# A change to a kernel

A Trainium2 kernel in raw Bass for eight cores. Each change is traced through the code before it is run; then its result is given, and at the end why.

## The inputs

The reference program's inputs, by name, type and shape, before any split over the cores:

~~~text
L0_attn_x: float32 [2, 2048, 256]
L0_attn_Wq: float32 [256, 256]
L0_attn_bq: float32 [256]
L0_attn_Wk: float32 [256, 256]
L0_attn_bk: float32 [256]
L0_attn_Wv: float32 [256, 256]
L0_attn_bv: float32 [256]
L0_attn_Wo: float32 [256, 256]
L0_attn_bo: float32 [256]
L0_attn_W_cross: float32 [16, 16, 16]
L0_attn_shift_weights: float32 [16, 8]
L0_attn_gate: float32 [16]
L0_ffn_w1_w: float32 [1024, 256]
L0_ffn_w1_s: float32 [1024]
L0_ffn_w2_w: float32 [1024, 256]
L0_ffn_w2_s: float32 [1024]
L0_ffn_h1_w: float32 [1024, 1024]
L0_ffn_h1_s: float32 [1024]
L0_ffn_h2_w: float32 [1024, 1024]
L0_ffn_h2_s: float32 [1024]
L0_ffn_w3_w: float32 [256, 1024]
L0_ffn_w3_s: float32 [256]
L0_c: float32 [2, 256]
L0_wmod: float32 [256, 1536]
L1_attn_w_in: float32 [256, 768]
L1_attn_b_in: float32 [768]
L1_attn_sf_w: float32 [768, 3]
L1_attn_sf_b: float32 [768]
L1_attn_f_w1: float32 [3, 64]
L1_attn_f_b1: float32 [64]
L1_attn_freq1: float32 [64]
L1_attn_f_w2: float32 [64, 64]
L1_attn_f_b2: float32 [64]
L1_attn_freq2: float32 [64]
L1_attn_f_w3: float32 [64, 64]
L1_attn_f_b3: float32 [64]
L1_attn_freq3: float32 [64]
L1_attn_f_wout: float32 [64, 256]
L1_attn_filt_bias: float32 [256]
L1_attn_w_out: float32 [256, 256]
L1_attn_b_out: float32 [256]
L1_ffn_wqkv: float32 [2, 256, 1536]
L1_ffn_q_scale: float32 [2, 64]
L1_ffn_k_scale: float32 [2, 64]
L1_ffn_wo: float32 [2, 512, 256]
L1_ffn_ln_g: float32 [2, 256]
L1_ffn_ln_b: float32 [2, 256]
L1_ffn_w1: float32 [2, 256, 1364]
L1_ffn_b1: float32 [2, 1364]
L1_ffn_w2: float32 [2, 682, 256]
L1_ffn_b2: float32 [2, 256]
L1_c: float32 [2, 256]
L1_wmod: float32 [256, 1536]
~~~

## The kernel

This version passes the check below. Parts that the changes do not touch are left out, as marked.

~~~python
import itertools
from contextlib import ExitStack
import numpy as np
import concourse.bass as bass
from concourse import mybir
from concourse.alu_op_type import AluOpType as ALU
F32 = mybir.dt.float32
F32R = mybir.dt.float32r
BF16 = mybir.dt.bfloat16
ACT = mybir.ActivationFunctionType
AX_X = mybir.AxisListType.X
CORES = 8
NB = 2
SPLIT = CORES // NB
P = 128
D = 256
DC = D // P
S = 2048
NT = 1024
# ... lines 20 to 26 left out
ENDS = [sum(ROWS[:k + 1]) for k in range(SPLIT)]
# ... lines 28 to 33 left out
FO = 64
UC = 3 * D // P
OW = 48
STRIDE = 3
SPAN = STRIDE * P
LAGS = -(-(NT + OW - 1) // SPAN)
NI = (S - LOC0) // OW
# ... lines 41 to 44 left out
QUADS = 4
MOVES = OW + STRIDE - 1
NX = STRIDE * (P - 1) + MOVES
# ... lines 48 to 62 left out
HALF = P // 2
SA, CA, GA, SB_, CB, GB = range(6)
class Tiles:
    def __init__(self, start, w, n):
        self.start, self.w, self.n = start, w, n
    def at(self, u):
        return slice(self.start + u * self.w, self.start + (u + 1) * self.w)
ALL = Tiles(0, 512, 4)
# ... lines 71 to 74 left out
def wait(eng, sem, count):
    if count > 0:
        eng.wait_ge(sem, count)
class Core:
    def __init__(self, nc, stack, io):
        self.nc, self.io, self.stack = nc, io, stack
        sb = lambda n, sh, d=F32: stack.enter_context(nc.sbuf_tensor(n, sh, d))
        self.X = sb("X", [P, DC, S])
        self.ones = sb("ones", [P, P])
        self.ident = sb("ident", [P, P])
        self.lower = sb("lower", [P, P], BF16)
        self.lower2 = sb("lower2", [P, 2, P], BF16)
        self.above2 = sb("above2", [P, 2, P], BF16)
        self.below2 = sb("below2", [P, 2, P], BF16)
        self.mask = sb("mask", [P, 2, P], BF16)
        self.eps = sb("eps", [P, 1])
        self.mod = sb("mod", [P, 2, 6, DC])
        self.cs = sb("cs", [P, DC, 2])
        self.PS = stack.enter_context(nc.psum_tensor("PS", [P, 8, 512], F32))
        self.written = self.sem("written")
        dram = lambda n, sh, d=F32: nc.dram_tensor(n, sh, d, kind="Internal").ap()
        self.qk_parts = dram("qk_parts", [2, 2, D, S])
        self.o_dram = dram("o_dram", [NH0, HD0 + 1, S])
        self.recip_dram = dram("recip_dram", [NH0, S])
        self.kpad = dram("kpad", [D, KW])
        self.y_dram = dram("y_dram", [D, S - LOC0])
    def sem(self, name):
        return self.nc.alloc_semaphore(name=name)
class Weights:
    def __init__(self, core, stack, tag, arrays):
        self.loaded = core.sem(tag + "loaded")
        self.buf, self.moves = {}, []
        for name, shape, sources in arrays:
            buf = stack.enter_context(core.nc.sbuf_tensor(tag + name, shape, F32))
            self.buf[name] = buf
            self.moves += [(buf[index], src) for index, src in sources]
        self.all = 16 * len(self.moves)
    def start(self, sp):
        for dst, src in self.moves:
            sp.dma_start(dst, src).then_inc(self.loaded, 16)
# ... lines 115 to 120 left out
    for at in cols:
# ... lines 122 to 126 left out
def setup(core, H, weights, wm, wm_in):
    nc, io, mod, PS = core.nc, core.io, core.mod, core.PS
    c_in, x_in = core.sem("su_c_in"), core.sem("su_x_in")
    filled, picked = core.sem("su_filled"), core.sem("su_picked")
    c_act, mod_ps, mod_sb, scaled = (core.sem("su_" + n) for n in ("c_act", "mod_ps", "mod_sb", "scaled"))
    cs = core.cs
    net_in, decay_in, zeroed, net_ps, arg_s, sin_s, tap_ps, taps_s, spread_s, kpad_out = (
        core.sem("ft_" + n) for n in "net_in decay_in zeroed net_ps arg sin tap_ps taps spread kpad_out".split())
# ... lines 135 to 137 left out
    with ExitStack() as st:
        sb = lambda n, s, d=F32: st.enter_context(nc.sbuf_tensor(n, s, d))
        cT = sb("cT", [P, DC, 2])
        first = sb("ft_first", [3, NT + FO])
# ... lines 142 to 147 left out
        spread = sb("ft_spread", [P, DC, NX, LAGS])
# ... lines 149 to 151 left out
        with nc.Block() as block:
# ... lines 153 to 166 left out
            def _(pool):
# ... lines 168 to 175 left out
                nc.gpsimd.memset(core.mask[:], 0.0).then_inc(filled, 1)
                pool.wait_ge(filled, 1)
# ... lines 178 to 186 left out
                for tile in range(2):
                    rows = slice(HALF * tile, HALF * (tile + 1))
# ... lines 189 to 199 left out
            def _(act):
                act.dma_start(first[:], io["f_first"]).then_inc(net_in, 16)
# ... lines 202 to 206 left out
                def lay_out(c):
# ... lines 208 to 212 left out
                    act.dma_start(core.kpad[c * P:(c + 1) * P], spread[:, c].rearrange("p x l -> p (x l)")).then_inc(kpad_out, 16)
# ... lines 214 to 229 left out
            def _(pe):
# ... lines 231 to 247 left out
                pe.wait_ge(filled, 1)
# ... lines 249 to 312 left out
class Norm:
    def __init__(self, core, st, tag, n, T, src, dst, scale, bias, ring=4):
        self.core, self.n, self.T, self.src, self.dst, self.scale, self.bias, self.ring = core, n, T, src, dst, scale, bias, ring
        self.mean, self.centred, self.squared, self.var, self.logged, self.rstd, self.normed, self.done = (
            core.sem(f"{tag}_{x}") for x in ("mean", "centred", "squared", "var", "logged", "rstd", "normed", "done"))
        sb = lambda name, sh: st.enter_context(core.nc.sbuf_tensor(f"{tag}_{name}", sh, F32))
        self.xc = [sb(f"xc{k}", [P, DC, T]) for k in range(4)]
        self.sq = [sb(f"sq{k}", [P, DC, T]) for k in range(2)]
        self.ln = [sb(f"ln{k}", [P, T]) for k in range(2)]
        self.rs = [sb(f"rs{k}", [P, T]) for k in range(2)]
# ... lines 323 to 337 left out
    def centre(self, dve, u):
        dve.wait_ge(self.mean, u + 1)
        wait(dve, self.done, u - 3)
# ... lines 341 to 343 left out
    def scale_shift(self, dve, u):
# ... lines 345 to 352 left out
        op.then_inc(self.done, 1)
# ... lines 354 to 364 left out
def layernorm(core, tag, n, T, src, dst, scale, bias, ahead, sync_work=None, pool_work=None, vector_work=None):
    nc = core.nc
    LAG = 2
    with ExitStack() as st:
        norm = Norm(core, st, tag, n, T, src, dst, scale, bias)
        with nc.Block() as block:
# ... lines 371 to 392 left out
            def _(dve):
                pipeline(lambda u: norm.centre(dve, u), lambda u: norm.scale_shift(dve, u))
                if vector_work:
                    dve.wait_ge(norm.done, n)
# ... lines 397 to 401 left out
def cut(nc, eng, hi, lo, x, sem, count):
    nc.vector.tensor_copy(hi, x).then_inc(sem, 1)
    eng.wait_ge(sem, count + 1)
    return nc.vector.tensor_tensor(lo, x, hi.bitcast(F32), ALU.subtract).then_inc(sem, 1)
# ... lines 406 to 412 left out
HD0 = D // NH0
HPC = P // HD0
MS0 = HD0 // 2
NBLK = S // P
QBLK0 = WIN0 // P
T0 = ALL.w
TB = T0 // P
N_PARTS = 2
HI, LO = range(N_PARTS)
PAD_ROW = 3 * HD0
STK = PAD_ROW + 1
AUG = STK + N_PARTS
RING = 4
NPT = 3
PAIRS = NBLK // 2
assert AUG <= HALF
def attn0_project_weights(core, st):
    io = core.io
    square = [P, DC, D]
    return Weights(core, st, "a0p_", [
        ("wq", square, [(WHOLE, by_chunk(io["wq"]))]), ("wk", square, [(WHOLE, by_chunk(io["wkT"]))]),
        ("wv", square, [(WHOLE, by_chunk(io["wvT"]))]),
# ... lines 435 to 441 stand in the diff
        core.sem("a0p_" + n) for n in names.split())
    parts_out = [core.sem(f"a0p_parts_out{b}") for b in range(2)]
    h_hi, h_lo, w_hi, w_lo = (core.sem("a0p_" + n) for n in "h_hi h_lo w_hi w_lo".split())
    QW, KW_, VW = range(3)
    KI, VI, MI, QI = range(4)
    ITEMS = [(u, x) for u in range(ALL.n) for x in ((KI, VI, MI, QI) if u == 0 else (KI, VI, QI))]
    AT = {item: n for n, item in enumerate(ITEMS)}
# ... lines 449 to 451 left out
    with ExitStack() as st:
        sb = lambda n, sh, d=F32: st.enter_context(nc.sbuf_tensor("a0p_" + n, sh, d))
        wq, wk, wv, bq, bk, gate, wc, wm = (W.buf[n] for n in "wq wk wv bq bk gate wc wm".split())
# ... lines 455 to 458 left out
        Hh, Hl = ([sb(f"H_{x}{b}", [P, DC, T0], F32R) for b in range(2)] for x in ("hi", "lo"))
        Wh, Wl = (sb(f"w_{x}", [P, 3, DC, D], F32R) for x in ("hi", "lo"))
        parts = [sb(f"parts{b}", [P, 2, N_PARTS, DC, T0], F32R) for b in range(2)]
        with nc.Block() as block:
            @block.sync
            def _(sp):
                sp.dma_start(pad[:], io["pad_keys"]).then_inc(pad_in, 16)
                for u in range(ALL.n):
                    for w, x in ((1, KI), (0, QI)):
                        sp.wait_ge(bank_read, AT[u, x] + 1)
# ... lines 469 to 476 stand in the diff
                nc.gpsimd.memset(one_rows[:].bitcast(F32), 1.0).then_inc(filled, 1)
                pool.wait_ge(filled, 2)
            @block.scalar
            def _(act):
                def cut_tile(u):
                    wait(act, bank_full, AT[u - 2, QI] + 1 if u >= 2 else 0)
                    nc.scalar.copy(Hh[u % 2][:], H[:, :, ALL.at(u)]).then_inc(h_hi, 1)
                cut_tile(0)
                act.wait_ge(W.loaded, W.all)
                for k, w in ((KW_, wk), (VW, wv)):
                    nc.scalar.copy(Wh[:, k], w[:]).then_inc(w_hi, 1)
                nc.scalar.activation(g[:], gate[:], ACT.Sigmoid).then_inc(sig, 1)
                act.wait_ge(pad_in, 16)
                nc.scalar.copy(pad_row[:], pad[:]).then_inc(pad_cut, 1)
                for n, (u, x) in enumerate(ITEMS):
                    b = u % 2
                    if x == KI:
                        if u + 1 < ALL.n:
                            cut_tile(u + 1)
                        act.wait_ge(bank_full, n + 1)
                        wait(act, parts_out[b], 64 * (u // 2))
# ... lines 498 to 500 left out
                    elif x == MI:
                        act.wait_ge(bank_full, n + 1)
                        nc.scalar.copy(Wh[:, QW], bank((u, x), 0).rearrange("p (k o) -> p k o", k=DC)).then_inc(w_hi, 1)
# ... lines 504 to 510 left out
                act.wait_ge(pad_cut, 1)
            @block.vector
            def _(dve):
                def cut_tile(u):
                    dve.wait_ge(h_hi, u + 1)
                    nc.vector.tensor_tensor(Hl[u % 2][:], H[:, :, ALL.at(u)], Hh[u % 2][:].bitcast(F32), ALU.subtract).then_inc(h_lo, 1)
# ... lines 517 to 526 left out
                nc.vector.tensor_scalar(A[:], A[:], float(HD0) ** -0.5, None, ALU.mult).then_inc(mixed, 1)
                dve.wait_ge(filled, 1)
                for n, (u, x) in enumerate(ITEMS):
# ... lines 530 to 538 left out
                    elif x == VI:
                        dve.wait_ge(bank_full, n + 1)
                        for j in range(2):
                            dst = VV[:, u * TB + 2 * j:u * TB + 2 * j + 2, :, 0:HD0]
# ... lines 543 to 557 left out
            def _(pe):
                for n, (u, x) in enumerate(ITEMS):
# ... lines 560 to 575 left out
                    elif x == VI:
                        for j in range(TB):
                            mm = products(nc, bank((u, x), j // 2)[:, (j % 2) * D:(j % 2 + 1) * D],
                                          [(h(k, chunk(j)), w(VW, k, WHOLE)) for k in range(DC)])
                    else:
                        if x == QI and u == 0:
                            pe.wait_ge(bank_read, AT[0, MI] + 1)
# ... lines 583 to 596 stand in the diff
    OB, SB, P1B = 0, 1, 5
    P1_RING = 3
    SUMS_AT = 0, 1
    def width(q, j, half):
        return P * max(0, min(4 * j + 3, (q - half) // 2) - 4 * j + 1)
    def halves(q, j):
        return sorted((half for half in range(2) if width(q, j, half)), key=lambda half: is_diag(q, j, half))
    def is_diag(q, j, half):
        return q % 2 == half and q // 8 == j
    def first_query(m, qc):
        return max(2 * m * P, qc * T0, QBLK0 * P)
    def is_diag2(m, qc):
        return m >= QBLK0 // 2 and first_query(m, qc) == 2 * m * P
    def s_width(m, qc, half):
        return (qc + 1) * T0 - first_query(m, qc) - P * half * is_diag2(m, qc)
    def first_block(g, kt):
        return next(i for i in range(NBLK // 4 + 1) if 4 * i + g >= max(kt, QBLK0))
    S2 = [(h, m, qc) for h in range(NH0) for m in range(PAIRS) for qc in range(4) if (qc + 1) * T0 > 2 * m * P]
    S2_AT = {key: x for x, key in enumerate(S2)}
    def order():
# ... lines 617 to 622 left out
        first = [(h, q, j, half) for h in range(NH0) for q in range(QBLK0, NBLK) for j in range(q // 8 + 1) for half in halves(q, j)]
        second = [(*s, half) for s in S2 for half in range(2)]
        third = [(h, kt) for h in range(NH0) for kt in range(NBLK)]
        at, tile, dve, act = 0.0, [0.0, 0.0], 0.0, 0.0
# ... lines 627 to 629 left out
        while n1 < len(first) or n2 < len(second) or n3 < len(third) or turns:
# ... lines 631 to 679 left out
            elif what == "s":
# ... lines 681 to 693 left out
        return out
    ORDER = order()
    P1 = [key for what, key in ORDER if what in "pt"]
    P1_AT = {key: slot for slot, key in enumerate(P1)}
    tile_of = lambda key: 0 if len(key) == 1 else key[3]
    P1_DONE = {key: sum(tile_of(k) == tile_of(key) for k in P1[:slot + 1]) for slot, key in enumerate(P1)}
# ... lines 700 to 707 stand in the diff
        neg = [sb(f"neg{b}", [P, NBLK]) for b in range(2)]
        coarse = [sb(f"coarse{b}", [P, NBLK], BF16) for b in range(2)]
        mparts = [sb(f"mparts{b}", [P, P // NBLK, NBLK]) for b in range(2)]
# ... lines 711 to 735 stand in the diff
                    sp.wait_ge(m_sb, h + 1)
# ... lines 737 to 748 stand in the diff
                        maxima(h + 1)
# ... lines 750 to 756 stand in the diff
                        dst = core.o_dram[h].rearrange("f (i g c) -> g f i c", g=4, c=P)[g]
                        src = O[h % 2][32 * g:32 * g + HD0 + 1, :].rearrange("f (i c) -> f i c", c=P)
                        sp.dma_start(dst[:, i0:], src[:, i0:]).then_inc(o_out[h % 2], 16)
                for b in range(2):
                    sp.wait_ge(o_out[b], N_OUT * NH0 // 2)
            @block.gpsimd
            def _(pool):
                def unpack(h):
                    wait(pool, pv_done, PAIRS * (h - RING + 1))
                    nc.gpsimd.tensor_copy(VU[h % RING][:], VV[:, :, h, :]).then_inc(vu, 1)
                def split(h):
# ... lines 768 to 773 left out
                    nc.gpsimd.tensor_copy(mparts[b][:, HI], coarse[b][:]).then_inc(part_s, 1)
                    nc.gpsimd.tensor_tensor(mparts[b][:, LO], neg[b][:], coarse[b][:], ALU.subtract).then_inc(part_s, 1)
                for h in range(RING):
# ... lines 777 to 782 left out
            def _(dve):
# ... lines 784 to 788 left out
                for slot, key in enumerate(P1):
                    h, ps = key[0], PS[:, P1B + slot % P1_RING]
                    dve.wait_ge(p1_ps[tile_of(key)], P1_DONE[key])
                    if len(key) == 1:
# ... lines 793 to 797 left out
                    h, q, j, half = key
                    nc.vector.tensor_reduce(mx[h % 2][:, q, 2 * j + half:2 * j + half + 1], ps[:, 0:width(q, j, half)],
                                            AX_X, ALU.max).then_inc(p1_read, 1)
                    if q == NBLK - 1 and j == 1 and half == halves(q, j)[-1]:
                        dve.wait_ge(p1_read, slot + 1)
                        wait(dve, part_s, 2 * (h - 1))
                        nc.vector.tensor_reduce(neg[h % 2][:], mx[h % 2][:], AX_X, ALU.max, negate=True).then_inc(neg_s, 1)
# ... lines 805 to 812 stand in the diff
                    wait(act, o_out[h % 2], N_OUT * (h // 2))
                    nc.scalar.copy(O[h % 2][:], PS[:, OB]).then_inc(o_sb, 1)
                for x, (h, m, qc) in enumerate(S2):
                    for half in range(2):
                        act.wait_ge(s_ps[half], x + 1)
                    wait(act, pv_done, PAIRS * h + m - NPT + 1)
                    lo, at, pt = first_query(m, qc), SB + 2 * (x % 2), PT[(PAIRS * h + m) % NPT]
                    if is_diag2(m, qc):
                        nc.scalar.activation(pt[:, 0, lo:(qc + 1) * T0], PS[:, at, lo - qc * T0:T0], ACT.Exp)
                        lo += P
                        nc.scalar.activation(pt[:, 1, lo:(qc + 1) * T0], PS[:, at + 1, lo - qc * T0:T0], ACT.Exp).then_inc(exp_done, 1)
                    else:
                        nc.scalar.activation(pt[:, :, lo:(qc + 1) * T0], PS[:, at:at + 2, lo - qc * T0:T0], ACT.Exp).then_inc(exp_done, 1)
                    if h and (m, qc) == SUMS_AT:
                        sums(h - 1)
                sums(NH0 - 1)
            @block.tensor
            def _(pe):
                tile = lambda half, k: slice(HALF * half, HALF * half + k)
                def pass1(h, q, j, half):
# ... lines 833 to 840 stand in the diff
                        for part in range(2):
                            nc.tensor.matmul(ps[:, w - P:w], core.lower2[tile(half, HALF), part], core.above2[tile(half, HALF), part],
                                             start=(part == 0), stop=True, skip_group_check=True)
                    nc.tensor.matmul(ps[:, 0:w], QS[h % RING][tile(half, STK), q * P:(q + 1) * P],
                                     KS[h % RING][tile(half, STK), j * T0:j * T0 + w],
                                     start=not diag, stop=True, skip_group_check=diag).then_inc(p1_ps[half], 1)
                def turn(h):
# ... lines 848 to 852 left out
                def pass2(h, m, qc, half):
# ... lines 854 to 858 left out
                    lo = (qc + 1) * T0 - s_width(m, qc, half)
                    ps = PS[:, SB + 2 * (x % 2) + half, lo - qc * T0:T0]
# ... lines 861 to 886 left out
def attn0_out(core, wm, wm_in):
    nc, io, PS, X = core.nc, core.io, core.PS, core.X
    T = WINDOW.w
    w_in, sums_in, recip, recip_out, gbo_s, o_ready, o_ps, o_sb, x_done = (
        core.sem("a0o_" + n) for n in "w_in sums_in recip recip_out gbo normed o_ps o_sb x_done".split())
    tile_in = [core.sem(f"a0o_tile_in{b}") for b in range(2)]
    mod_ps, mod_sb, gate_parts, mod_done = (core.sem("a0o_" + n) for n in "mod_ps mod_sb gate_parts mod_done".split())
    mod, MOD = core.mod, 4
    rows = P // NH0
    pieces = lambda ap: ap[:, WIN0:S].rearrange("h (a t) -> h a t", a=rows)
    with ExitStack() as st:
        sb = lambda n, sh, d=F32: st.enter_context(nc.sbuf_tensor("a0o_" + n, sh, d))
# ... lines 899 to 905 left out
        with nc.Block() as block:
            @block.sync
            def _(sp):
                sp.dma_start(sums[:], pieces(core.o_dram[:, HD0])).then_inc(sums_in, 16)
# ... lines 910 to 992 left out
class Chunk:
    def __init__(self, half, layer, o, n_k, n_out, source):
        self.half, self.layer, self.o, self.n_k, self.n_out, self.source = half, layer, o, n_k, n_out, source
# ... lines 996 to 998 left out
class FfnBuffers:
    def __init__(self, core, st):
        io = core.io
        sb = lambda n, sh, d=F32: st.enter_context(core.nc.sbuf_tensor("f0_" + n, sh, d))
        self.raw = [sb(f"raw{k}", [P, FC, P]) for k in range(RAW)]
        self.hi = [sb(f"w_hi{k}", [P, FC, P], F32R) for k in range(CUT)]
        self.lo = [sb(f"w_lo{k}", [P, FC, P], F32R) for k in range(CUT)]
        self.raw_in = [core.sem(f"f0_raw_in{k}") for k in range(RAW)]
        self.scales = {n: sb(n, [P, k]) for n, k in (("s1", FC), ("s2", FC), ("sh1", FC), ("sh2", FC), ("s3", DC))}
        self.chunks = []
        for half in range(HALVES):
            for layer, n, n_k, n_out in ((PAIR_, FC, 2 * DC, 2), (H1, FC, FC, 1), (H2, FC, FC, 1), (W3, DC, FC, 1)):
                source = {PAIR_: io["w12"], H1: io["h1"], H2: io["h2"], W3: io["w3"]}[layer]
                self.chunks += [Chunk(half, layer, o, n_k, n_out, source[o]) for o in range(n)]
    def load(self, sp, m):
        c = self.chunks[m]
        sp.dma_start(self.raw[m % RAW][:, 0:c.n_k], c.source).then_inc(self.raw_in[m % RAW], 16)
# ... lines 1016 to 1018 left out
def ffn0(core, H, W):
# ... lines 1020 to 1022 left out
    scales_in, scales, w_cut, x_cut, pair_ps, tanh_s, half_s, gate_s, d_ps, gelu_s, w3_ps, x_done, done_s = (
        core.sem("f0_" + n) for n in
# ... lines 1025 to 1028 left out
    for half in range(HALVES):
# ... lines 1030 to 1033 left out
    before = {PAIR_: ("H", DC), H1: (PAIR_, FC), H2: (H1, FC), W3: (H2, FC)}
# ... lines 1035 to 1045 left out
    with ExitStack() as st:
        sb = lambda n, sh, d=F32: st.enter_context(nc.sbuf_tensor("f0_" + n, sh, d))
# ... lines 1048 to 1058 left out
        with nc.Block() as block:
            @block.sync
            def _(sp):
                for n, name in (("s1", "w1s"), ("s2", "w2s"), ("sh1", "h1s"), ("sh2", "h2s"), ("s3", "w3s")):
                    sp.dma_start(W.scales[n][:], io[name]).then_inc(scales_in, 16)
# ... lines 1064 to 1067 left out
            def _(pe):
                def product(out, m, c, t, k0, n_k, done):
# ... lines 1070 to 1078 left out
                    return mm.then_inc(done, 1)
# ... lines 1080 to 1098 left out
            def _(act):
                nc.scalar.preload_act_table_set("gelu_and_others")
                act.wait_ge(scales, 1)
                for c in chunks:
                    for t in range(TPH):
# ... lines 1104 to 1108 left out
                        elif c.layer != W3:
# ... lines 1110 to 1113 left out
                            sh = sh1 if c.layer == H1 else sh2
                            nc.scalar.activation(tmp[p % TMP][:], PS[:, DENSE_BANK + i % 4, 0:T], ACT.Gelu, scale=sh[:, c.o:c.o + 1]).then_inc(gelu_s, 1)
            @block.vector
            def _(dve):
# ... lines 1118 to 1122 left out
                def cut_weights(m):
# ... lines 1124 to 1126 left out
                    dve.wait_ge(W.raw_in[m % RAW], 16 * (m // RAW + 1))
# ... lines 1128 to 1167 left out
    at = WINDOW.at(u)
    return slice(at.start - KEEP0, at.stop - KEEP0)
def kept(u):
    at = WINDOW.at(u)
# ... lines 1172 to 1174 left out
class Strips:
    def __init__(self, core, st):
        self.core = core
        self.n = D // STRIP
        self.buf = [st.enter_context(core.nc.sbuf_tensor(f"strip{k}", [P, STRIP, MOVES, LAGS], F32)) for k in range(STRIPS)]
        self.loaded = [core.sem(f"strip_in{k}") for k in range(STRIPS)]
    def load(self, sp, g):
        src = bass.AP(self.core.kpad.tensor, g * STRIP * KW, [[STRIDE * LAGS, P], [KW, STRIP], [1, MOVES * LAGS]])
        sp.dma_start(self.buf[g % STRIPS][:].rearrange("p c n l -> p c (n l)"), src).then_inc(self.loaded[g % STRIPS], 16)
# ... lines 1184 to 1189 left out
def conv_inputs(core, H, VB, X0, R, W, strips):
    nc, io, PS = core.nc, core.io, core.PS
    T = WINDOW.w
    zeroed, pj_ps, pj_sb, edge_s, tap_s, uc_s, v_s, tr_ps, rr_s, rr2_s, hist = (
        core.sem("ci_" + n) for n in "zeroed pj_ps pj_sb edge tap uc v tr_ps rr rr2 hist".split())
    chunks = [(2, 3, 4, 5) + ((0, 1) if WINDOW.at(u).start >= KEEP0 else ()) for u in range(WINDOW.n)]
    items = [(u, o) for u in range(WINDOW.n) for o in chunks[u]]
    before = [sum(len(c) for c in chunks[:u]) for u in range(WINDOW.n)]
    edges = {}
    for k, end in enumerate(ENDS):
# ... lines 1200 to 1206 left out
        ready.sort(key=newest)
# ... lines 1208 to 1210 left out
    with ExitStack() as st:
        sb = lambda n, sh, d=F32: st.enter_context(nc.sbuf_tensor("ci_" + n, sh, d))
# ... lines 1213 to 1216 left out
        with nc.Block() as block:
# ... lines 1218 to 1222 left out
            def _(pe):
# ... lines 1224 to 1230 left out
                def turn(u):
                    pe.wait_ge(v_s, DC * (u + 1))
                    for n, (tile, windows) in enumerate(turns):
# ... lines 1234 to 1238 left out
                        for i, j in enumerate(windows):
                            first = S - 1 - newest(j)
# ... lines 1241 to 1244 left out
                pe.wait_ge(W.loaded, W.all)
# ... lines 1246 to 1251 left out
            def _(act):
                act.wait_ge(W.loaded, W.all)
# ... lines 1254 to 1258 left out
                def spread(u):
                    for n, (tile, windows) in enumerate(turns):
                        if tile != u or by_dve(n):
                            continue
                        act.wait_ge(tr_ps, n + 1)
                        for i, j in enumerate(windows):
                            op = nc.scalar.activation(R[:, :, j], PS[:, 6 + n % 2, i * D:(i + 1) * D], ACT.Copy, scale=valid[:, j:j + 1])
                        op.then_inc(rr_s, 1)
# ... lines 1267 to 1272 left out
            def _(dve):
# ... lines 1274 to 1278 left out
                dve.wait_ge(W.loaded, W.all)
                n_edge = n_tap = n_v = 0
                for m, (u, o) in enumerate(items):
# ... lines 1282 to 1299 left out
                    dst = X0[:, c, kept(u)] if o < DC else X1[:, c] if o < 2 * DC else a
                    nc.vector.scalar_tensor_tensor(dst, U[b][:, o, 0:T], fw[:, o, 0:1], a, ALU.mult, ALU.add).then_inc(uc_s, 1)
# ... lines 1302 to 1315 left out
def long_conv(core, R, strips):
# ... lines 1317 to 1320 left out
    SPS = STRIP // QUADS
    SLOTS = D // QUADS
    PARTS = 4
    PER_PART = strips.n // PARTS
    with ExitStack() as st:
        Rs = [st.enter_context(nc.sbuf_tensor(f"lc_R{k}", [P, STRIP, NJ], F32)) for k in range(STRIPS)]
        Y = st.enter_context(nc.sbuf_tensor("lc_Y", [P, SLOTS, OW], F32))
        with nc.Block() as block:
# ... lines 1329 to 1359 left out
            def _(act):
                for b in range(STRIPS):
                    act.sem_inc(freed[b], 1)
                dst = core.y_dram.rearrange("(s q) (m n) -> q m s n", q=QUADS, n=OW)
                for g in range(strips.n):
                    act.wait_ge(group_done, g + 1)
                    for q in range(QUADS):
                        rows = slice(32 * q, 32 * q + NI)
# ... lines 1368 to 1370 left out
                    if (g + 1) % PER_PART == 0:
                        part, slots = g // PER_PART, slice((g + 1 - PER_PART) * SPS, (g + 1) * SPS)
# ... lines 1373 to 1383 left out
        sb = lambda n, sh, d=F32: st.enter_context(nc.sbuf_tensor("co_" + n, sh, d))
# ... lines 1385 to 1436 left out
LT = S - LOC0
NW = LT // P
HID = 682
HCS = [min(P, HID - o) for o in range(0, HID, P)]
# ... lines 1441 to 1456 left out
class Step:
    def __init__(self, keys, queries, pieces, units, windows, qwindows):
        self.keys, self.queries = keys, queries
        self.tokens = slice(LOC0 + keys[0] * P, LOC0 + (keys[-1] + 1) * P)
        self.qk, self.k, self.units, self.v, self.q = pieces * QK, pieces * IC, units, windows, qwindows
        self.u = pieces
        self.n_units = len(queries) * NH1 // 2
        self.w = len(keys) * P
        self.slots = self.n_units - 1 + OUT_LAG
# ... lines 1466 to 1484 left out
def attn1(core, layer, Y, Yn, W, tab, masks, zero_edge):
# ... lines 1486 to 1490 left out
    v_ps, v_sb, s_ps, mx_s, nb_s, exp_s, rsum_s, norm_s, tr_ps, pt_s, pv_ps, o_sb, wo_ps, y_done, edge_s = (
        core.sem(tag + n) for n in
# ... lines 1493 to 1496 left out
    with ExitStack() as st:
        sb = lambda n, sh, d=F32: st.enter_context(nc.sbuf_tensor(tag + n, sh, d))
# ... lines 1499 to 1512 left out
        def slots(att, prj, attend, project, after=None):
# ... lines 1514 to 1532 left out
        with nc.Block() as block:
            @block.tensor
            def _(pe):
                pe.wait_ge(W.loaded, W.all)
                def step(att, prj):
                    def attend(s):
# ... lines 1539 to 1541 left out
                        if s < att.n_units:
# ... lines 1543 to 1545 left out
                            ks, rows = keys(att, s), slice(HD1 * h, HD1 * (h + 1))
# ... lines 1547 to 1634 left out
            def _(act):
                nc.scalar.preload_act_table_set("natural_log_exp_and_others")
                def step(att, prj):
                    def attend(s):
                        if s < att.n_units:
                            act.wait_ge(nb_s, att.units + s + 1)
                            wait(act, tr_ps, att.units + s - 3)
                            ks = keys(att, s)
# ... lines 1643 to 1648 left out
                        if 0 <= z < att.n_units:
# ... lines 1650 to 1653 left out
                            nc.scalar.copy(PTb[z % 4][:, :, kb:], src[:, :, kb:]).then_inc(pt_s, 1)
                    def project(x):
# ... lines 1656 to 1668 left out
                        if x < QK:
# ... lines 1670 to 1672 left out
                            nc.scalar.copy(raw[x % 2][:, 0:prj.w], PS[:, PJ, 0:prj.w]).then_inc(raw_s, 1)
# ... lines 1674 to 1680 left out
                        if x >= V_PIECE:
                            w = x - V_PIECE
                            act.wait_ge(v_ps, prj.v + w + 1)
                            nc.scalar.copy(V[:, prj.keys[w]], PS[:, (PJ, SW)[w % 2]]).then_inc(v_sb, 1)
                    def after(s):
                        if s >= OUT_LAG + 2 and (s - OUT_LAG - 2) % 4 == 0:
# ... lines 1687 to 1690 left out
                            nc.scalar.copy(OT[:, :, w * P:(w + 1) * P], PS[:, OB].rearrange("p (c t) -> p c t", c=IC)).then_inc(o_sb, 1)
# ... lines 1692 to 1694 left out
            def _(dve):
                dve.wait_ge(W.loaded, W.all)
                def step(att, prj):
                    def attend(s):
# ... lines 1699 to 1707 left out
                        if 1 <= s <= att.n_units:
# ... lines 1709 to 1711 left out
                            p, ks = Pb[(s - 1) % 4], keys(att, s - 1)
# ... lines 1713 to 1770 left out
def ffn1(core, layer, Y, H, W, zero_edge):
    nc, io, PS, X = core.nc, core.io, core.PS, core.X
    tag = f"f1{layer}_"
    ag_ps, gelu_s, hid_s, hid_cut, w2_ps, y_done, out_s, edge_s, h_hi, h_lo, w_hi, w_lo = (
        core.sem(tag + n) for n in "ag_ps gelu hid hid_cut w2_ps y_done out edge h_hi h_lo w_hi w_lo".split())
# ... lines 1776 to 1779 left out
    with ExitStack() as st:
        sb = lambda n, sh, d=F32: st.enter_context(nc.sbuf_tensor(tag + n, sh, d))
# ... lines 1782 to 1795 left out
        with nc.Block() as block:
# ... lines 1797 to 1806 left out
            def _(pe):
                for u in range(tiles.n):
                    pe.wait_ge(h_lo, u + 1)
                    for x in range(HC + lag):
# ... lines 1811 to 1820 left out
                        if z >= 0:
                            pe.wait_ge(hid_cut, 2 * (HC * u + z + 1))
                            rows = slice(0, HCS[z])
# ... lines 1824 to 1831 left out
            def _(act):
                def cut_tile(u):
                    nc.scalar.copy(h_parts[0][:, :, tile(u)], H[:, :, tile(u)]).then_inc(h_hi, 1)
                def cut_weights(x):
                    nc.scalar.copy(chunk(w1_parts[0], x), chunk(w1, x))
                    nc.scalar.copy(w2_parts[0][:, x], w2[:, x]).then_inc(w_hi, 1)
                cut_tile(0)
                act.wait_ge(W.loaded, W.all)
# ... lines 1840 to 1854 left out
            def _(dve):
# ... lines 1856 to 1865 left out
                dve.wait_ge(W.loaded, W.all)
                for x in range(CUT_AHEAD):
                    cut_weights(x)
                for u in range(tiles.n):
                    for x in range(HC):
                        g = HC * u + x
                        rows = slice(0, HCS[x])
# ... lines 1873 to 1899 left out
def local_layers(core):
    nc, io, mod = core.nc, core.io, core.mod
    zeroed, tab_in, pad_in, masked, edge_s = (core.sem("ll_" + n) for n in "zeroed tab_in pad_in masked edge".split())
    with ExitStack() as st:
        sb = lambda n, sh, d=F32: st.enter_context(nc.sbuf_tensor(n, sh, d))
# ... lines 1905 to 1907 left out
        pads = sb("pads", [P, LT])
# ... lines 1909 to 1915 left out
        def load(sp):
            sp.dma_start(pads[:], io["local_pads"].broadcast_to([P, LT])).then_inc(pad_in, 16)
            sp.dma_start(edge[:], io["edge"]).then_inc(tab_in, 16)
            sp.dma_start(lgb[:], io["l_ln"]).then_inc(tab_in, 16)
            attn_w[0].start(sp)
            sp.dma_start(tab[:], io["tables"].rearrange("a p t -> p a t")).then_inc(tab_in, 16)
            sp.wait_ge(tab_in, 48)
# ... lines 1923 to 1927 left out
        def prepare(dve):
# ... lines 1929 to 1933 left out
            for k in (BELOW, ABOVE):
                nc.vector.tensor_tensor(masks[:, 1:, k * P:(k + 1) * P], windows(core.mask[:, k]),
                                        pads[:, k * P:(NW - 1 + k) * P].rearrange("p (w t) -> p w t", t=P), ALU.max).then_inc(masked, 1)
# ... lines 1937 to 1943 left out
        for layer, (src, dst) in enumerate(((Y, Z), (Z, Y))):
            tiles = FFN_TILES[layer]
            with nc.cleanup_on_exit():
                attn1(core, layer, src, dst, attn_w[layer], tab, masks, zero_edge)
                with ExitStack() as inner:
                    W = ffn1_weights(core, inner, layer)
                    H = inner.enter_context(nc.sbuf_tensor(f"H{3 + layer}", [P, DC, tiles.n * tiles.w], F32))
                    layernorm(core, f"ln{4 + layer}", tiles.n, tiles.w, lambda c, u: shifted(dst, c, tiles.at(u)),
                              lambda c, u: H[:, c, u * tiles.w:(u + 1) * tiles.w],
                              lambda c: lgb[:, layer, 0, c:c + 1], lambda c: lgb[:, layer, 1, c:c + 1], W,
                              attn_w[layer + 1].start if layer + 1 < DEPTH else None)
                    ffn1(core, layer, dst, H, W, zero_edge)
def program(nc, io):
    with ExitStack() as stack:
        core = Core(nc, stack, io)
# ... lines 1959 to 1961 left out
        def norm(tag, tiles, H, modulation, ahead):
            at = lambda buf: lambda c, u: buf[:, c, tiles.at(u)]
            layernorm(core, tag, tiles.n, tiles.w, at(X), at(H), *modulation, ahead)
        with nc.cleanup_on_exit(), nc.sbuf_tensor("wm", [P, 2, DC, 6 * D], F32) as wm:
            wm_in = core.sem("wm_in")
            with ExitStack() as st:
# ... lines 1968 to 1979 stand in the diff
                W = FfnBuffers(core, st)
                H = st.enter_context(nc.sbuf_tensor("H1", [P, DC, S], F32))
                norm("ln1", WINDOW, H, modulated(0, CB, SB_), W)
                ffn0(core, H, W)
        with nc.cleanup_on_exit():
            with ExitStack() as st:
                VB = st.enter_context(nc.sbuf_tensor("VB", [P, DC, S - OLDEST], F32))
                X0 = st.enter_context(nc.sbuf_tensor("X0", [P, DC, S - KEEP0], F32))
                R = st.enter_context(nc.sbuf_tensor("R", [P, D, NJ], F32))
                strips = Strips(core, st)
                with ExitStack() as inner:
                    W = conv_inputs_weights(core, inner)
                    H = inner.enter_context(nc.sbuf_tensor("H2", [P, DC, S - WIN0], F32))
                    layernorm(core, "ln2", WINDOW.n, WINDOW.w, lambda c, u: X[:, c, WINDOW.at(u)],
                              lambda c, u: H[:, c, u * WINDOW.w:(u + 1) * WINDOW.w], *modulated(1, CA, SA), W)
                    conv_inputs(core, H, VB, X0, R, W, strips)
# ... lines 1996 to 2012 left out
    half = np.arange(0, HD1, 2, dtype=f32)
# ... lines 2014 to 2023 left out
def stretch_constants(k):
    end = ENDS[k]
# ... lines 2026 to 2089 left out
def kernel(**inputs):
# ... lines 2091 to 2096 left out
    io = {k[3:]: nc.dram_tensor(k, v.shape, mybir.dt.from_np(v.dtype), kind="ExternalInput").ap()
          for k, v in arrays[0].items()}
    io["out"] = nc.dram_tensor("out", (D, OUT_ROWS), F32, kind="ExternalOutput").ap()
# ... lines 2100 to 2106 left out
~~~

## The check

Each version is built for the chip and then run in the instruction-level simulator with its race detector on. The run must end, and the outputs must be finite and agree with the reference within bounds. A version can fail by a data race, a semaphore race, a deadlock, NaN or inf, wrong values, a read of memory that it has not written, or a refusal by the build. The simulator fills memory that was never written with NaN and refuses most reads of bytes that still belong to an earlier tile.

## Change 1, to the kernel above

~~~diff
--- before.py
+++ after.py
@@ -435,7 +435,39 @@
         ("wc", [P, DC, P], [(WHOLE, io["wc_bd"].rearrange("k p o -> p k o"))]),
         ("wm", [P, DC, P], [(WHOLE, io["shift_bd"].rearrange("k p o -> p k o"))]),
         ("bq", [P, DC], [(WHOLE, io["bq"])]), ("bk", [P, DC], [(WHOLE, io["bk"])]), ("gate", [P, DC], [(WHOLE, io["gate_rep"])])])
-def attn0_project(core, H, VV, W, pad_row, one_rows):
+class Stacks:
+    def __init__(self, core, st):
+        sb = lambda n, sh: st.enter_context(core.nc.sbuf_tensor("a0s_" + n, sh, F32R))
+        self.core = core
+        self.QS, self.KS = [sb("QS0", [P, S])], [sb("KS0", [P, S // 2])]
+        self.stack_in = [core.sem(f"a0s_stack_in{p}") for p in range(RING)]
+        self.rows_in = [core.sem(f"a0s_rows_in{p}") for p in range(RING)]
+    def more(self, st):
+        sb = lambda n, sh: st.enter_context(self.core.nc.sbuf_tensor("a0s_" + n, sh, F32R))
+        self.QS += [sb(f"QS{p}", [P, S]) for p in range(1, RING)]
+        self.KS += [sb(f"KS{p}", [P, S // 2]) for p in range(1, RING)]
+    def load(self, queue, h, half, first=0, end=S):
+        at, rows = HALF * half, slice(h * HD0, (h + 1) * HD0)
+        by_parity = lambda ap: ap.rearrange("r (e two c) -> two r e c", two=2, c=P)[half]
+        spread = lambda ap: ap.rearrange("r (e c) -> r e c", c=P)
+        q, k = self.core.qk_parts[0], self.core.qk_parts[1]
+        qs, ks, done = self.QS[h % RING], self.KS[h % RING], self.stack_in[h % RING]
+        n, blocks = end - first, slice(first // 2, end // 2)
+        queue.dma_start(qs[at:at + 2 * HD0, first:end].bitcast(F32),
+                        q[HI:HI + 1, rows, first:end].broadcast_to([2, HD0, n])).then_inc(done, 16)
+        for copy, part in enumerate((LO, HI, HI)):
+            queue.dma_start(spread(ks[at + copy * HD0:at + (copy + 1) * HD0, blocks].bitcast(F32)),
+                            by_parity(k[part, rows, first:end])).then_inc(done, 16)
+        queue.dma_start(qs[at + 2 * HD0:at + 3 * HD0, first:end].bitcast(F32), q[LO, rows, first:end]).then_inc(done, 16)
+    def constants(self, queue, p, half, pad_row, one_rows):
+        at = HALF * half
+        spread = lambda ap: ap.rearrange("r (e c) -> r e c", c=P)
+        pads = pad_row[:].bitcast(F32).rearrange("r (e two c) -> r two e c", two=2, c=P)[:, half]
+        ones, done = one_rows[:].bitcast(F32), self.rows_in[p]
+        queue.dma_start(spread(self.KS[p][at + PAD_ROW:at + STK, :].bitcast(F32)), pads).then_inc(done, 16)
+        queue.dma_start(self.KS[p][at + STK:at + AUG, :].bitcast(F32), ones).then_inc(done, 16)
+        queue.dma_start(self.QS[p][at + PAD_ROW:at + STK, :].bitcast(F32).rearrange("o (a c) -> o a c", a=2), ones).then_inc(done, 16)
+def attn0_project(core, H, VV, W, pad_row, one_rows, stacks):
     nc, io, PS = core.nc, core.io, core.PS
     names = "sig mixed bank_full bank_read k_hi q_hi filled pad_in pad_cut bias_s"
     sig, mixed, bank_full, bank_read, k_hi, q_hi, filled, pad_in, pad_cut, bias_s = (
@@ -469,8 +501,14 @@
                         for part in range(N_PARTS):
                             dst = core.qk_parts[w, part].rearrange("(c p) s -> p c s", p=P)[:, :, ALL.at(u)]
                             sp.dma_start(dst, parts[u % 2][:, w, part].bitcast(F32)).then_inc(parts_out[u % 2], 16)
-                for b in range(2):
-                    sp.wait_ge(parts_out[b], 64 * ALL.n // 2)
+                    if u == 0:
+                        sp.wait_ge(pad_cut, 1)
+                        sp.wait_ge(filled, 2)
+                        for half in range(2):
+                            stacks.constants(sp, 0, half, pad_row, one_rows)
+                    sp.wait_ge(parts_out[u % 2], 64 * (u // 2 + 1))
+                    for half in range(2):
+                        stacks.load(sp, 0, half, u * T0, (u + 1) * T0)
             @block.gpsimd
             def _(pool):
                 nc.gpsimd.memset(VV[:], 1.0).then_inc(filled, 1)
@@ -583,14 +621,13 @@
                         for c in range(DC):
                             mm = products(nc, bank((u, x), c), [(w(QW if x == QI else KW_, k, chunk(c)), h(k, WHOLE)) for k in range(DC)])
                     mm.then_inc(bank_full, 1)
-def attn0_scores(core, VV, pad_row, one_rows):
+def attn0_scores(core, VV, pad_row, one_rows, stacks):
     nc, io, PS = core.nc, core.io, core.PS
     names = "neg_clear vu mx_set p1_read neg coarse part m_sb exp_done pv_done o_sb"
     neg_clear, vu, mx_set, p1_read, neg_s, coarse_s, part_s, m_sb, exp_done, pv_done, o_sb = (
         core.sem("a0s_" + n) for n in names.split())
     p1_ps, s_ps = ([core.sem(f"a0s_{n}{half}") for half in range(2)] for n in ("p1_ps", "s_ps"))
-    stack_in = [core.sem(f"a0s_stack_in{p}") for p in range(RING)]
-    rows_in = [core.sem(f"a0s_rows_in{p}") for p in range(RING)]
+    stack_in, rows_in = stacks.stack_in, stacks.rows_in
     m_in = [core.sem(f"a0s_m_in{b}") for b in range(2)]
     o_out = [core.sem(f"a0s_o_out{b}") for b in range(2)]
     N_IN, N_ROWS, N_MAX, N_OUT = 16 * 10, 16 * 6, 16 * 2, 16 * 4
@@ -700,8 +737,8 @@
     P1_FIRST = {h: next(key for key in P1 if key[0] == h and len(key) > 1) for h in range(NH0)}
     with ExitStack() as st:
         sb = lambda n, sh, d=F32: st.enter_context(nc.sbuf_tensor("a0s_" + n, sh, d))
-        QS = [sb(f"QS{p}", [P, S], F32R) for p in range(RING)]
-        KS = [sb(f"KS{p}", [P, S // 2], F32R) for p in range(RING)]
+        stacks.more(st)
+        QS, KS = stacks.QS, stacks.KS
         VU = [sb(f"VU{p}", [P, NBLK, HD0 + 1]) for p in range(RING)]
         PT = [sb(f"PT{k}", [P, 2, S]) for k in range(NPT)]
         mx = [sb(f"mx{b}", [P, NBLK, 4]) for b in range(2)]
@@ -711,25 +748,7 @@
         mrow = [sb(f"mrow{b}", [N_PARTS * NBLK, P], F32R) for b in range(2)]
         O = [sb(f"O{b}", [P, T0]) for b in range(2)]
         with nc.Block() as block:
-            by_parity = lambda ap: ap.rearrange("r (e two c) -> two r e c", two=2, c=P)
             spread = lambda ap: ap.rearrange("r (e c) -> r e c", c=P)
-            def load(queue, h, half):
-                at = HALF * half
-                rows = slice(h * HD0, (h + 1) * HD0)
-                q, k = core.qk_parts[0], core.qk_parts[1]
-                qs, ks, done = QS[h % RING], KS[h % RING], stack_in[h % RING]
-                queue.dma_start(qs[at:at + 2 * HD0, :].bitcast(F32), q[HI:HI + 1, rows, :].broadcast_to([2, HD0, S])).then_inc(done, 16)
-                for x, part in enumerate((HI, LO, HI)):
-                    dst = spread(ks[at + x * HD0:at + (x + 1) * HD0, :].bitcast(F32))
-                    queue.dma_start(dst, by_parity(k[part, rows, :])[half]).then_inc(done, 16)
-                queue.dma_start(qs[at + 2 * HD0:at + 3 * HD0, :].bitcast(F32), q[LO, rows, :]).then_inc(done, 16)
-            def constants(queue, p, half):
-                at = HALF * half
-                pads = pad_row[:].bitcast(F32).rearrange("r (e two c) -> r two e c", two=2, c=P)[:, half]
-                ones = one_rows[:].bitcast(F32)
-                queue.dma_start(spread(KS[p][at + PAD_ROW:at + STK, :].bitcast(F32)), pads).then_inc(rows_in[p], 16)
-                queue.dma_start(KS[p][at + STK:at + AUG, :].bitcast(F32), ones).then_inc(rows_in[p], 16)
-                queue.dma_start(QS[p][at + PAD_ROW:at + STK, :].bitcast(F32).rearrange("o (a c) -> o a c", a=2), ones).then_inc(rows_in[p], 16)
             @block.sync
             def _(sp):
                 def maxima(h):
@@ -737,12 +756,10 @@
                     for half in range(2):
                         dst = QS[h % RING][HALF * half + STK:HALF * half + AUG, :].bitcast(F32)
                         sp.dma_start(spread(dst), mrow[h % 2][:].bitcast(F32)).then_inc(m_in[h % 2], 16)
-                load(sp, 0, 0)
-                constants(sp, 0, 0)
                 for h in range(1, RING):
                     for half in range(2):
-                        load(sp, h, half)
-                        constants(sp, h, half)
+                        stacks.load(sp, h, half)
+                        stacks.constants(sp, h, half, pad_row, one_rows)
                 maxima(0)
                 for h in range(NH0):
                     if h + 1 < NH0:
@@ -750,7 +767,7 @@
                     if h + RING < NH0:
                         sp.wait_ge(pv_done, PAIRS * (h + 1))
                         for half in range(2):
-                            load(sp, h + RING, half)
+                            stacks.load(sp, h + RING, half)
                     sp.wait_ge(o_sb, h + 1)
                     for g in range(4):
                         i0 = first_block(g, 0)
@@ -805,8 +822,6 @@
                         dve.wait_ge(neg_s, h + 1)
             @block.scalar
             def _(act):
-                load(act, 0, 1)
-                constants(act, 0, 1)
                 nc.scalar.preload_act_table_set("exp_and_others")
                 def sums(h):
                     act.wait_ge(pv_done, PAIRS * (h + 1))
@@ -833,8 +848,12 @@
                     key = h, q, j, half
                     slot = P1_AT[key]
                     if key == P1_FIRST[h]:
-                        pe.wait_ge(stack_in[h % RING], N_IN * (h // RING + 1))
                         pe.wait_ge(rows_in[h % RING], N_ROWS)
+                    if h == 0:
+                        if q % TB == 0 or key == P1_FIRST[h]:
+                            pe.wait_ge(stack_in[0], N_IN * (q // TB + 1))
+                    elif key == P1_FIRST[h]:
+                        pe.wait_ge(stack_in[h % RING], N_IN * (h // RING + (ALL.n if h % RING == 0 else 1)))
                     wait(pe, p1_read, slot - P1_RING + 1)
                     ps, w, diag = PS[:, P1B + slot % P1_RING], width(q, j, half), is_diag(q, j, half)
                     if diag:
@@ -1968,12 +1987,13 @@
                 VV = st.enter_context(nc.sbuf_tensor("VV", [P, NBLK, NH0, HD0 + 1], F32))
                 pad_row = st.enter_context(nc.sbuf_tensor("pad_row", [1, S], F32R))
                 one_rows = st.enter_context(nc.sbuf_tensor("one_rows", [AUG - STK, S // 2], F32R))
+                stacks = Stacks(core, st)
                 with ExitStack() as inner:
                     W = attn0_project_weights(core, inner)
                     H = inner.enter_context(nc.sbuf_tensor("H", [P, DC, S], F32))
                     setup(core, H, W, wm, wm_in)
-                    attn0_project(core, H, VV, W, pad_row, one_rows)
-                attn0_scores(core, VV, pad_row, one_rows)
+                    attn0_project(core, H, VV, W, pad_row, one_rows, stacks)
+                attn0_scores(core, VV, pad_row, one_rows, stacks)
             attn0_out(core, wm, wm_in)
         with nc.cleanup_on_exit():
             with ExitStack() as st:
~~~

### Trace

1. The diff in order.
 - `class Stacks` owns `QS0` ([P, S]) and `KS0` ([P, S // 2]) and the semaphores `stack_in[p]`, `rows_in[p]`. `more` makes rings 1 to 3. `load` gains a token range, and the K copies become (LO, HI, HI).
 - In `attn0_project`, the sync queue loses the closing waits on both `parts_out`. Per tile it now has a `parts_out` wait and two tile loads into ring 0. At u = 0 it also issues the constants after `pad_cut` and `filled`.
 - `attn0_scores` takes the semaphores and buffers from `stacks`; the local `load` and `constants` go.
 - Head 0's loads leave both SP and Activation in the scores block.
 - PE waits on `stack_in[0]` in four levels for head 0, and on shifted totals for later heads.
 - `program` creates `stacks` before the inner stack.

2. K copy order. Query rows hold HI, HI, LO; key rows were HI, LO, HI and are now LO, HI, HI. The contraction is qHI·kLO + qHI·kHI + qLO·kHI, the same three products as before in another order. Values hold.

3. Shapes. For u = 1, `first` = 512, `end` = 1024, `blocks` = 256:512, so the destination spreads to [HD0, 2, 128]. `by_parity` on 512 tokens gives e = 2, hence [HD0, 2, 128] for one half. For u = 3, blocks 768:1024 end exactly at S // 2. The query slice is 512 wide on both sides. `HI`, `LO`, `RING`, `PAD_ROW`, `STK` and `AUG` are module names.

4. Does each load read DRAM bytes that have landed? Tile u sends 2 × 2 = 4 stores, 64 counts on `parts_out[u % 2]`. The waits are 64 (u = 0), 64 (u = 1, other semaphore), 128 and 128. Tile 2's stores are issued after the wait for tile 0's 64, so the levels do not mix. After u = 3 both semaphores have been awaited at 128, which is what the removed closing waits required. Heads 1 to 3, loaded in the next block by SP, are covered too.

5. Constants. `pad_row` is written by `nc.scalar.copy(pad_row[:], pad[:]).then_inc(pad_cut, 1)`, and both memsets raise `filled` to 2; SP waits for each before `stacks.constants`. Neither producer needs SP beyond `pad_in`, which SP starts first. No cycle forms. `rows_in[0]` gets 2 × 3 × 16 = 96 = `N_ROWS`.

6. Lifetime and space. Transfers still flying when the project block ends read `qk_parts`, `pad_row` and `one_rows` and write `QS0`/`KS0`; all of these outlive `inner`. The added SBUF during setup and projection is 8 + 4 = 12 KiB per partition. The projection's visible large tensors (X 16, wm 24, H 16, parts 32, cut tiles 16, cut weights 12, VV about 17, and smaller ones) leave room below about 208 KiB with the addition. Setup's total cannot be formed from the printed lines. The scores block holds the same bytes as before.

7. Totals for later heads. `stack_in[0]` receives 4 tiles × 10 transfers × 16 = 640 for head 0, then 160 for head 4. The wait for h = 4 is 160 × (1 + 4) = 800 = 640 + 160. For h = 1 it is 160 on another semaphore. Head 4's load follows `pv_done` at `PAIRS`, after head 0's reads. These agree.

8. Head 0's columns. Query block q lies in tile q // 4, and `width` admits only key blocks up to q, so tiles 0 to q // 4 suffice. Pass 2 of head 0 needs the maxima, hence every pass 1 of head 0, by which time PE has made the q = 12 wait of 640. Column coverage is right, provided each level really means "those tiles".

9. Does each level mean that? PE waits `N_IN * (q // TB + 1)`: 160, 320, 480, 640. Whether intermediate levels occur depends on `QBLK0`, whose value is left out. `S2` contains (h, 0, 0), and its width is `(qc + 1) * T0 - first_query(m, qc)` = 512 − 128·`QBLK0`, which must be positive; so `QBLK0` is at most 3. The first wait is therefore 160, then 320, 480 and 640.

10. Which increments can meet 160? SP issues ten transfers for tile 0, then tile 1's stores, waits on `parts_out[1]`, and issues ten more on the same `stack_in[0]`. Nowhere does SP wait on `stack_in[0]` between tiles. By the time PE enters the scores block, SP has left the project block, so all 40 transfers are issued and up to 640 counts are pending on one semaphore. The Trainium skill's DMA page says that with two DMAs in flight sharing a semaphore, a later one's engine completions can fill the count; it asks for one semaphore per in-flight slot.

11. Could something else order the batches? Tile 1's stores follow tile 0's loads on the SP queue, and SP waits for those stores before tile 1's loads. That page calls the completion increment a strongly ordered write behind every earlier write of the same SDMA engine. The stores start on 128 partitions, so they may spread over all sixteen engines and in practice push tile 0's writes ahead. That is an argument about engine spread, not a wait on `stack_in[0]`. By semaphores alone, tile 0's loads have no edge to tile 1's, and the same page says completion is not FIFO per issuing engine. A detector that orders transfers only through waits sees 160 as reachable by a mix of tile 0 and tile 1 increments. Elsewhere the printed code keeps separate semaphores per slot (`parts_out[b]`, `m_in[b]`, `raw_in[k]`), so that a level is reached only with one batch outstanding.

12. Old wait against new: the single batch of ten transfers for head 0 was awaited at its full 160, with nothing further outstanding on the semaphore. The new waits at 160, 320 and 480 are partial counts of an outstanding 640.

13. Weighing. Arithmetic, shapes, DRAM ordering, totals and lifetimes close. What remains is PE's wait at 160 × (q // 4 + 1) on `stack_in[0]`, which increments of several unsequenced tile loads can meet. It exists in every schedule, and it is met at head 0's first pass-1 matmul. The forecast is a semaphore race; the doubt is whether the detector credits same-queue order of the interposed stores.

Verdict before the run: it fails with a semaphore race (chance of passing: 25 in 100).

### Result

The version failed with a semaphore race.

~~~text
SemaphoreRace: PE (I-4173) waits for semaphore $102 a0s_stack_in0 >= 160, which can be met by SP (I-373) (incremented it to 16), SP (I-374) (incremented it to 32), SP (I-375) (incremented it to 48), SP (I-376) (incremented it to 64), SP (I-377) (incremented it to 80), SP (I-378) (incremented it to 96), SP (I-379) (incremented it to 112), SP (I-380) (incremented it to 128), SP (I-381) (incremented it to 144), SP (I-382) (incremented it to 160) and also by SP (I-424) (incremented it to 496), SP (I-425) (incremented it to 512), SP (I-426) (incremented it to 528), SP (I-427) (incremented it to 544), SP (I-428) (incremented it to 560), SP (I-429) (incremented it to 576), SP (I-430) (incremented it to 592), SP (I-431) (incremented it to 608), SP (I-432) (incremented it to 624), SP (I-433) (incremented it to 640): on hardware the wait may pass after either.
~~~

## Trying a fix

Step 10 found this fault: PE's wait at 160 counts tile 0's I-373 to I-382, while tile 3's I-424 to I-433, counted to 496 to 640, are ordered after neither that wait nor those increments. Each tile needs its own semaphore; stack_in[0] then serves only heads 4 and later.

~~~diff
--- before.py
+++ after.py
@@ -442,4 +442,5 @@
         self.QS, self.KS = [sb("QS0", [P, S])], [sb("KS0", [P, S // 2])]
         self.stack_in = [core.sem(f"a0s_stack_in{p}") for p in range(RING)]
+        self.tile_in = [core.sem(f"a0s_tile_in{u}") for u in range(ALL.n)]
         self.rows_in = [core.sem(f"a0s_rows_in{p}") for p in range(RING)]
     def more(self, st):
@@ -452,5 +453,6 @@
         spread = lambda ap: ap.rearrange("r (e c) -> r e c", c=P)
         q, k = self.core.qk_parts[0], self.core.qk_parts[1]
-        qs, ks, done = self.QS[h % RING], self.KS[h % RING], self.stack_in[h % RING]
+        qs, ks = self.QS[h % RING], self.KS[h % RING]
+        done = self.tile_in[first // T0] if h == 0 else self.stack_in[h % RING]
         n, blocks = end - first, slice(first // 2, end // 2)
         queue.dma_start(qs[at:at + 2 * HD0, first:end].bitcast(F32),
@@ -852,7 +854,7 @@
                     if h == 0:
                         if q % TB == 0 or key == P1_FIRST[h]:
-                            pe.wait_ge(stack_in[0], N_IN * (q // TB + 1))
+                            pe.wait_ge(stacks.tile_in[q // TB], N_IN)
                     elif key == P1_FIRST[h]:
-                        pe.wait_ge(stack_in[h % RING], N_IN * (h // RING + (ALL.n if h % RING == 0 else 1)))
+                        pe.wait_ge(stack_in[h % RING], N_IN * (h // RING + (h % RING > 0)))
                     wait(pe, p1_read, slot - P1_RING + 1)
                     ps, w, diag = PS[:, P1B + slot % P1_RING], width(q, j, half), is_diag(q, j, half)
~~~

Each tile semaphore receives exactly 2 × 5 × 16 = 160, so no other tile can fill its count. PE meets tiles 0 to 3 in query order before the columns it reads. Head 4 then waits for 160 on stack_in[0], issued after pv_done. Four more semaphores are needed; the message's $102 suggests room below 256. The left-out order of pass 1 and a hidden second race are the remaining risks. Chance of passing: 87 in 100.

The patched version passed the check.

The pass bears out that each of the four tile counts is met in full. The patch cures the fault, keeps the tile loads in the project block and spends four more semaphores; it was not run on a chip. "Each tile needs its own semaphore" is too strong: an SP wait on `stack_in[0]` before each next tile's loads would also order the batches. The printed code shows no other place to mend.

## Why change 1 failed

The deciding rule is the detector's: a DMA's increment that a wait for DMA increments did not count is safe only if ordered after the wait or after the counted increments. Before the change, head 0's ten transfers were one batch, and the next on that semaphore followed `pv_done`.

Harm on a chip is unclear. The Trainium skill's DMA page warns of shared semaphores, yet its strongly ordered increments, with the interposed 128-partition stores, may land tile 0 first.

The trace in hindsight. The forecast was right, decided by steps 9 and 10: the first wait is 160, on a semaphore still gaining counts. Step 11 says "reachable by a mix of tile 0 and tile 1 increments"; the message pairs tile 0 with the last ten, which are tile 3.

Step 13's doubt, whether the interposed stores are credited, is answered for this wait: the message reports tile 3's increments in spite of those stores. Step 9 bounded `QBLK0` without its printed value, and step 8 leaned on the partly left-out `order()`. In the patched version the full count on `tile_in[u]` guards each tile's reads.

To carry over. When one batch of DMA loads is split into several on one semaphore, check whether any partial-count wait can run while a later batch's increments are ordered neither after it nor after the increments that it counts. Include the last batch in that check.
